# Mamba-2 style sequence mixer followed by a quantized gated feed-forward layer

A Trainium2 kernel in Tile, and a series of changes to it. Each change is traced through the code, then its result is given.

The kernel records every instruction as a `Step` through `Recorder` and then emits them in an order that `issue` computes from a cost model, the ranks, and the slots of its own pools. The work is cut into nine segments: `mixer` normalises, projects, convolves and scans 128 tokens at a time, and `ffn` widens, applies a gated GELU and narrows. Matrix products go to three PSUM pools, `banks_a`, `banks_f` and `banks_d`, with 2, 4 and 2 banks. The packed feed-forward weights are unpacked by bit operations and multiplied by per-column scales, those of `g_pack` and `u_pack` while segment 0 is in the mixer. Waits between engines come from the framework, which follows the accesses to each tile.

## The inputs

The reference program's inputs, by name, type and shape:

~~~text
L0_attn_u: float32 [4, 1024, 256]
L0_attn_in_proj_kernel: float32 [256, 1288]
L0_attn_conv1d_weight: float32 [768, 4]
L0_attn_conv1d_bias: float32 [768]
L0_attn_dt_bias: float32 [8]
L0_attn_A_log: float32 [8]
L0_attn_D: float32 [8]
L0_attn_norm_weight: float32 [512]
L0_attn_out_proj_kernel: float32 [512, 256]
L0_ffn_gate_W_packed: int32 [2048, 128]
L0_ffn_gate_scales: float32 [2048, 8]
L0_ffn_up_W_packed: int32 [2048, 128]
L0_ffn_up_scales: float32 [2048, 8]
L0_ffn_down_W_packed: int32 [256, 1024]
L0_ffn_down_scales: float32 [256, 64]
~~~

## The kernel

This version passes the check below. Parts that the changes do not touch are left out, as marked.

~~~python
import math
from contextlib import ExitStack
import concourse.bass as bass
import concourse.tile as tile
from concourse import mybir
from concourse._compat import with_exitstack
F32 = mybir.dt.float32
I32 = mybir.dt.int32
U8 = mybir.dt.uint8
F8 = mybir.dt.float8e4
AF = mybir.ActivationFunctionType
ALU = mybir.AluOpType
PSUM = bass.MemoryType.PSUM
P = 128
EPS = 1e-5
NB, L, DM = 4, 1024, 256
DI, NH, HD, DS = 512, 8, 64, 128
DPROJ = 2 * DI + 2 * DS + NH
NF = (DI + 2 * DS) // P
SEGS = [(0, 0, 256), (0, 256, 256)] + [(b, 0, 512) for b in range(1, NB)] + \
    [(b, 512, 512) for b in range(NB)]
TMAX = 512
CMAX = TMAX // P
HALF = TMAX // 2
WARM, WARM_FROM = 40, 9000.0
EARLY = 60000.0
FRONT = 2 + 1 + NF
MASKED = -1.0e30
MLP = 2048
NN = MLP // P
C0, C1 = 0.7978845608028654, 0.044715
class View:
    def __init__(self, buf, chain=()):
        self.buf, self.chain = buf, chain
    def __getitem__(self, at):
        return View(self.buf, self.chain + (lambda a: a[at],))
    def rearrange(self, *p, **k):
        return View(self.buf, self.chain + (lambda a: a.rearrange(*p, **k),))
    def bitcast(self, *p):
        return View(self.buf, self.chain + (lambda a: a.bitcast(*p),))
    def unsqueeze(self, *p):
        return View(self.buf, self.chain + (lambda a: a.unsqueeze(*p),))
    def to_broadcast(self, *p):
        return View(self.buf, self.chain + (lambda a: a.to_broadcast(*p),))
    def partition_broadcast(self, *p):
        return View(self.buf, self.chain + (lambda a: a.partition_broadcast(*p),))
    def on(self, slot):
        a = slot
        for f in self.chain:
            a = f(a)
        return a
class Buffer:
    def __init__(self, pool, kind):
        self.pool, self.slot, self.left, self.product = pool, None, 0, None
        self.kind = kind
        self.touched = []
class Pool:
    def __init__(self, slots, ahead=1):
        self.slots, self.ahead = slots, ahead
        self.free = [(0.0, k) for k in range(len(slots))]
        self.waiting, self.full = [], set()
    def get(self, kind=None):
        b = Buffer(self, kind)
        self.waiting.append(b)
        return View(b)
    def may_start(self, b):
        if b.slot is not None:
            return 0.0
        if not self.free:
            return None
        at = 0
        while at < self.ahead and at < len(self.waiting) and self.waiting[at] is not b:
            at += 1
        if at >= self.ahead or at >= len(self.waiting) or (at > 0 and len(self.free) < 2):
            return None
        return min(self.free)[0]
    def take(self, b):
        when, b.slot = min(self.free)
        assert b.kind != "seeded" or b.slot in self.full
        (self.full.add if b.kind else self.full.discard)(b.slot)
        self.free.remove((when, b.slot))
        self.waiting.remove(b)
class Step:
    pass
SLACK = {"SP": 1500.0, **{(e, "PE"): 600.0 for e in ("DVE", "ACT", "POOL")},
# ... lines 86 to 104 left out
class Recorder:
    ENGINES = {"tensor": "PE", "vector": "DVE", "scalar": "ACT", "gpsimd": "POOL", "sync": "SP"}
    def __init__(self, nc):
        self.nc, self.steps, self.key, self.floor = nc, [], None, 0.0
    def __getattr__(self, engine):
        if engine not in self.ENGINES:
            raise AttributeError(engine)
        return Queue(self, engine)
    def add(self, engine, name, args, kwargs):
# ... lines 114 to 155 left out
        st.repeats = any(x == 0 and n > 1 for v in ins for x, n in
                         v.on(v.buf.pool.slots[0]).ap)
        st.pointers = sum(isinstance(kwargs.get(k), View) for k in ("bias", "scale"))
        st.space = [v.on(v.buf.pool.slots[0]).space for v in ins]
        st.bytes = 4
# ... lines 161 to 167 left out
    def width(shape):
        n = 1
        for d in shape[1:]:
            n *= d
        return n
    @staticmethod
    def weigh(st):
        e, n = st.engine, st.n
        if e == "PE":
            cols = Recorder.width(st.shapes[0])
            if st.name == "transpose":
                return max(109.0, cols * 0.42), 220.0
            return 2 * max(109.0, cols * 0.837), 220.0
        if e == "DVE":
            if st.name == "bn_stats":
                return 60 + n * 1.05, 130.0
            if st.name == "tensor_scalar" and bass.MemoryType.PSUM not in st.space:
                return 70 + n * 0.53, 130.0
            return 65 + n * 1.05 + (0 if st.name == "tensor_tensor" else 20), 130.0
        if e == "ACT":
            if st.name == "dma_start":
                return 500.0, 0.0
            acc = 93 if "accum_out" in st.kwargs else 0
            return 110 + n * 0.72 + 75 * st.pointers + acc, 160.0
        if e == "POOL":
            if st.name == "memset":
                return 60 + n * 1.2, 70.0
            if ALU.pow in st.args:
                return 523.0, 70.0
            if st.name == "affine_select":
                return 40 + n * 1.0, 70.0
            return (250 if n < 40 else 60 + n * 1.9), 70.0
        return 60.0, 0.0
    def issue(self, tc, rank, patience):
        steps = self.steps
        follows = [[] for _ in steps]
        for st in steps:
            st.missing = len(st.before)
            st.ready = st.floor
            st.rank = rank(st)
            for b in st.before:
# ... lines 209 to 216 left out
        while len(order) < len(steps):
            best = None
            for e, sts in open_.items():
                when = {}
                for st in sts:
                    starts = [b.pool.may_start(b) for b in st.buffers]
                    if None not in starts:
                        when[st] = max(starts + [st.ready, free[e]])
                if when:
                    first = min(when.values()) + patience(e, min(when.values()))
                    pick = min((st for st in when if when[st] <= first),
                               key=lambda st: (st.rank, st.at))
                    if best is None or when[pick] < best[0]:
                        best = when[pick], pick
            assert best is not None, "the buffers do not suffice"
            t, st = best
            e = st.engine
            st.start = t
            free[e] = t + st.busy * (1.0 if e == "PE" and t < EARLY else 1.0)
            st.end = free[e] + st.after
            if st.name == "dma_start":
# ... lines 238 to 248 left out
            for f in follows[st.at]:
# ... lines 250 to 254 left out
                elif flows:
                    r = st.end
                else:
                    r = st.start
                f.ready = max(f.ready, r)
# ... lines 260 to 263 left out
        with tc.manual_schedule():
            for st in order:
                real = lambda a: a.on(a.buf.pool.slots[a.buf.slot]) if isinstance(a, View) else a
                getattr(getattr(self.nc, st.queue), st.name)(
                    *[real(a) for a in st.args], **{k: real(a) for k, a in st.kwargs.items()})
class Queue:
    def __init__(self, rec, queue):
        self.rec, self.queue = rec, queue
    def __getattr__(self, name):
        def call(*args, **kwargs):
            st = self.rec.add(Recorder.ENGINES[self.queue], name, args, kwargs)
            st.queue = self.queue
            return st
        return call
def rank(st):
    kind, s = st.key
    if kind == "ffn":
        return 25 + 10 * s if st.engine == "PE" else 5
    if kind == "down":
        return 27 + 10 * s
    return {"load": 0, "small": 11, "mix": 10 + 10 * s if s < 2 else 10 * s - 10, "w": 14 + 10 * s, "z": 13, "const": 12,
            "warm": 1000}[kind]
@with_exitstack
def mamba_ffn_kernel(
    ctx: ExitStack,
    tc: tile.TileContext,
    u: bass.AP,
    w_in: bass.AP,
    conv_w: bass.AP,
    conv_b: bass.AP,
    dt_bias: bass.AP,
    a_log: bass.AP,
    d_skip: bass.AP,
    norm_w: bass.AP,
    w_out: bass.AP,
    g_pack: bass.AP,
    g_scale: bass.AP,
    u_pack: bass.AP,
    u_scale: bass.AP,
# ... lines 303 to 305 left out
):
    r = Recorder(tc.nc)
    sb = ctx.enter_context(tc.tile_pool(name="sb", bufs=1))
    psum = ctx.enter_context(tc.tile_pool(name="psum", bufs=1, space=PSUM))
    hbm = ctx.enter_context(tc.tile_pool(name="hbm", bufs=1, space=bass.MemoryType.DRAM))
    def pool(name, shape, k=1, ahead=2, of=None, dtype=F32):
        of = of or sb
        return Pool([of.tile(shape, dtype, name=f"{name}{j}") for j in range(k)], ahead)
    def fixed(name, shape):
        return pool(name, shape).get()
    def given(ap):
        return Pool([ap]).get()
    u, w_in, conv_w, conv_b, dt_bias, a_log, d_skip, norm_w, w_out = map(
        given, (u, w_in, conv_w, conv_b, dt_bias, a_log, d_skip, norm_w, w_out))
    g_pack, g_scale, u_pack, u_scale, d_pack, d_scale, out = map(
        given, (g_pack, g_scale, u_pack, u_scale, d_pack, d_scale, out))
    banks_a = pool("a", [P, 512], 2, 3, psum)
    banks_f = pool("f", [P, 512], 4, 2, psum)
    banks_d = pool("d", [P, 512], 2, 2, psum)
    pools = {
        "x": pool("x", [P, CMAX, DM], 3), "xnT": pool("xnT", [P, 2, TMAX]),
# ... lines 327 to 331 left out
        "xfT": pool("xfT", [P, 2, TMAX], 2), "act": pool("act", [P, HALF], 3, 3),
        "fo": pool("fo", [P, DM], 2), "cst": pool("cst", [CMAX * NH, P], 2),
        "rows": pool("rows", [CMAX * NH, P], 2, of=hbm), "dec": pool("dec", [P, 3 * CMAX * NH], 2),
        "edge": pool("edge", [P, NF, 3], 2), "part": pool("part", [P, NF, 3], 2),
        **{k + who: pool(k + who, shape, 4, 4) for who in "mf"
           for k, shape in (("mv", [P, CMAX, 2]), ("st", [P, 6]), ("rs", [P, CMAX]))},
        "one": pool("one", [P, 1], 24, 8),
        **{k: pool(k, [P, CMAX * NH], 2)
           for k in ("dtv", "dte", "dtz", "dtz2", "dt", "da", "ncs", "dtd")},
    }
    def get(tag):
        return pools[tag].get()
    def rows_of(s):
        b, t0, T = SEGS[s]
        return b * L + t0, T
    shared = {}
    def by_segment(s, tag, cut):
        if s > 1:
            return cut(get(tag), slice(0, SEGS[s][2]))
        if tag not in shared:
            shared[tag] = get(tag)
        return cut(shared[tag], slice(SEGS[s][1], SEGS[s][1] + SEGS[s][2]))
    xs = {}
    def load_x(s):
        r0, T = rows_of(s)
        x = by_segment(s, "x", lambda t, c: t[:, c.start // P : c.stop // P, :])
        r.floor = (0.0, 1500.0, 40000.0)[min(s, 2)]
        r.sync.dma_start(out=x, in_=u[r0 : r0 + T, :].rearrange("(i p) d -> p i d", p=P))
        r.floor = 0.0
        xs[s] = x
    win = fixed("win", [P, 2, DPROJ])
    def load_win(c0, c1, queue=r.sync):
        queue.dma_start(out=win[:, :, c0:c1],
                         in_=w_in[:, c0:c1].rearrange("(k p) m -> p k m", p=P))
    r.key = ("load", 0)
    load_x(0)
    load_win(2 * DI, DPROJ)
    load_win(DI, 2 * DI)
    small_loads = {}
    for name, shape, src in (("dtb", [P, NH], dt_bias), ("aneg", [P, NH], a_log),
                             ("cw", [P, NF, 4], conv_w), ("cb", [P, NF], conv_b),
                             ("dsk", [P, NH], d_skip), ("nw", [P, DI // P], norm_w)):
        t = small_loads[name] = fixed(name, shape)
        if name == "cw":
            src = src.rearrange("p (f k) -> p f k", k=4)
        elif name in ("dtb", "aneg", "dsk"):
            src = src[0].partition_broadcast(P)
        r.sync.dma_start(out=t, in_=src)
    dtb, aneg, cw, cb, dsk, nw = [small_loads[k] for k in ("dtb", "aneg", "cw", "cb", "dsk", "nw")]
    ident = fixed("ident", [P, P])
    r.gpsimd.memset(ident, 0.0)
    r.gpsimd.affine_select(out=ident, in_=ident, compare_op=ALU.not_equal, fill=1.0, base=0,
                           pattern=[[-1, P]], channel_multiplier=1)
    mhalf = fixed("mhalf", [P, CMAX])
    r.gpsimd.memset(mhalf, -0.5)
    r.key = ("const", 0)
    upper = fixed("upper", [P, P])
    r.gpsimd.memset(upper, 1.0)
    r.gpsimd.affine_select(out=upper, in_=upper, compare_op=ALU.is_ge, fill=0.0,
                           base=0, pattern=[[1, P]], channel_multiplier=-1)
    lower = fixed("lower", [P, P])
    r.gpsimd.memset(lower, 1.0)
    r.gpsimd.affine_select(out=lower, in_=lower, compare_op=ALU.is_gt, fill=0.0,
                           base=0, pattern=[[-1, P]], channel_multiplier=1)
    masked = fixed("masked", [P, P])
    r.gpsimd.memset(masked, 0.0)
    r.gpsimd.affine_select(out=masked, in_=masked, compare_op=ALU.is_ge, fill=MASKED,
                           base=0, pattern=[[1, P]], channel_multiplier=-1)
    ones = fixed("ones", [P, P])
    r.gpsimd.memset(ones, 1.0)
    spread = fixed("spread", [8, P])
    r.gpsimd.memset(spread, 1.0)
    r.gpsimd.affine_select(out=spread, in_=spread, compare_op=ALU.is_ge, fill=0.0,
                           base=0, pattern=[[1, P]], channel_multiplier=-16)
    r.gpsimd.affine_select(out=spread, in_=spread, compare_op=ALU.is_ge, fill=0.0,
                           base=15, pattern=[[-1, P]], channel_multiplier=16)
    wo = fixed("wo", [P, DI // P, DM])
    wide = fixed("wide", [P, 4 * MLP])
    wg, wu = [wide[:, j * 2 * MLP : (j + 1) * 2 * MLP].rearrange("p (k n) -> p k n", k=2)
              for j in range(2)]
    nblk = 2 * 7 * HALF
    blocks = [wide[:, j * nblk : (j + 1) * nblk].rearrange("p (m b c) -> p m b c", m=2, b=7)
              for j in range(2)]
    xsum = wide[:, 2 * nblk : 2 * nblk + 4 * HALF].rearrange("p (k c) -> p k c", k=4)
    sums = fixed("sums", [P, 4, HALF])
    stock = pool("stock", [NN // 4, P, 2, 7, HALF], of=hbm).get()
    wd = fixed("wd", [P, 2, MLP])
    state = [fixed(f"state{b}", [P, DI]) for b in range(NB)]
    tails = [fixed(f"tail{b}", [P, NF, 3]) for b in range(NB)]
    big = [fixed(f"big{j}", [P, 2 * MLP]) for j in range(2)]
    def over_heads(v, n):
        return v.unsqueeze(2).to_broadcast([P, NH, n])
    def little(tag, n):
        return get(tag)[:, :n]
    def rstd_of(var, n, factor=1.0):
        v = get("rsm")[:, :n]
        r.gpsimd.tensor_scalar(v, var, factor, EPS * factor, ALU.mult, ALU.add)
        r.gpsimd.tensor_tensor(v, v, mhalf[:, :n], ALU.pow)
        return v
    def stats_of(rows, who="m"):
        n = len(rows)
        mv = get("mv" + who)[:, :n, :]
        for i, row in enumerate(rows):
            st = get("st" + who)
            r.vector.bn_stats(st, row)
            r.vector.bn_aggr(mv[:, i, :], st)
        return mv
    def prepare_small():
        r.scalar.activation(aneg, aneg, AF.Exp)
        r.vector.tensor_scalar_mul(aneg, aneg, -1.0)
        r.floor = 7500.0
        r.vector.tensor_scalar_mul(cw, cw, 0.5)
        r.vector.tensor_scalar_mul(cb, cb, 0.5)
        r.floor = 0.0
    def prepare_z(use):
        load_win(0, DI, r.scalar)
        r.floor = use
        for kk in range(2):
            r.scalar.activation(win[:, kk, 0:DI], win[:, kk, 0:DI], AF.Copy, scale=0.5)
    def prepare_wo(use):
        r.scalar.dma_start(out=wo, in_=w_out.rearrange("(c p) m -> p c m", p=P))
        r.floor = use
        n = DI // P
        mean = fixed("mean", [P, n])
        for c in range(n):
            r.scalar.activation(wo[:, c, :], wo[:, c, :], AF.Identity, scale=nw[:, c : c + 1],
                                accum_out=mean[:, c : c + 1])
        r.gpsimd.tensor_scalar(mean, mean, 1.0 / DM, 0.0, ALU.mult, ALU.add)
        for c in range(n):
            r.gpsimd.tensor_tensor(wo[:, c, :], wo[:, c, :],
                                   mean[:, c : c + 1].to_broadcast([P, DM]), ALU.subtract)
    def unpack(pack, scale, room, dst, queues, spare=None, by_product=False, own=0, use=0.0):
        w, sc = room[:, :MLP].bitcast(I32), room[:, MLP:]
        queues[0].dma_start(out=w, in_=pack)
        if by_product:
            few = dst.rearrange("p k n -> p (k n)")[:8, :MLP]
            queues[1].dma_start(out=few, in_=scale)
        else:
            queues[1].dma_start(out=sc, in_=scale.unsqueeze(1).to_broadcast([8, 16, MLP]))
        r.floor = use
        if spare is None:
            by, lo, hi = [get("th") for _ in range(3)]
        else:
            by, lo, hi = [spare[:, k * 512 : (k + 1) * 512] for k in range(3)]
        sg = get("yo").rearrange("p h c -> p (h c)").bitcast(I32)
        r.scalar.copy(by.bitcast(U8), w.bitcast(U8).rearrange("p (n k) -> p n k", k=4)[:, :, 0])
        by, lo, hi = by.bitcast(I32), lo.bitcast(I32), hi.bitcast(I32)
        r.vector.tensor_scalar(lo, by, 0x07070707, 2, ALU.bitwise_and, ALU.logical_shift_left)
        r.vector.tensor_scalar(sg, by, 4, 0x80808080 - (1 << 32),
                               ALU.logical_shift_left, ALU.bitwise_and)
        r.vector.tensor_tensor(lo, lo, sg, ALU.bitwise_or)
        r.vector.tensor_scalar(hi, by, 2, 0x1C1C1C1C, ALU.logical_shift_right, ALU.bitwise_and)
        r.vector.tensor_scalar(sg, by, 0x80808080 - (1 << 32), None, ALU.bitwise_and)
        r.vector.tensor_tensor(hi, hi, sg, ALU.bitwise_or)
        for q in range(4):
            cols = slice(q * 512, (q + 1) * 512)
            by_column = sc[:, cols]
            if by_product:
                bank = banks_d.get()
                r.tensor.matmul(bank, lhsT=spread, rhs=few[:, cols], start=True, stop=True)
                r.scalar.copy(by_column, bank)
            for par, codes in enumerate((lo, hi)):
                (r.vector if q < own else r.gpsimd).tensor_tensor(
                    dst[:, par, cols], codes.bitcast(F8)[:, cols], by_column, ALU.mult)
    def weight_sums():
        for m, w in enumerate((wg, wu)):
            for b, (kk, c0) in enumerate(((0, 0), (1, 0), (1, MLP // 2))):
                r.sync.dma_start(
                    out=stock[:, :, m, b, :].rearrange("k p c -> p k c"),
                    in_=w[:, kk, c0 : c0 + MLP // 2].rearrange("p (k c) -> p k c", c=HALF))
            for k in range(NN // 4):
                lo = slice(k * HALF, (k + 1) * HALF)
                hi = slice(MLP // 2 + k * HALF, MLP // 2 + (k + 1) * HALF)
                a11, a12, a21, a22 = w[:, 0, lo], w[:, 1, lo], w[:, 0, hi], w[:, 1, hi]
                t = sums
                r.gpsimd.tensor_tensor(t[:, 0, :], a21, a22, ALU.add)
                r.gpsimd.tensor_tensor(t[:, 1, :], t[:, 0, :], a11, ALU.subtract)
                r.gpsimd.tensor_tensor(t[:, 2, :], a11, a21, ALU.subtract)
                r.gpsimd.tensor_tensor(t[:, 3, :], a12, t[:, 1, :], ALU.subtract)
                r.sync.dma_start(out=stock[k, :, m, 3:7, :], in_=t)
    xfT = {}
    def mixer(s):
        b, t0, T = SEGS[s]
        NC = T // P
        W = NC * NH
        v_ = {}
        def ps_a():
            v_["n"] = v_.get("n", 0) + 1
            if s == 0:
                return banks_f.get()
            return (banks_d if s == 1 and v_["n"] % 2 else banks_a).get()
        def norm_in():
            x = v_["x"] = xs[s]
            mv = stats_of([x[:, i, :] for i in range(NC)])
            rs = rstd_of(mv[:, :, 1], NC)
            xnT = v_["xnT"] = by_segment(s, "xnT", lambda t, c: t[:, :, c])
            pT = [ps_a() for kk in range(2)]
            for i in range(NC):
                xn = get("xn")
                r.vector.tensor_scalar(xn, x[:, i, :], mv[:, i, 0:1], rs[:, i : i + 1],
                                        ALU.subtract, ALU.mult)
                for kk in range(2):
                    r.tensor.transpose(pT[kk][:, i * P : (i + 1) * P],
                                        xn[:, kk * P : (kk + 1) * P], ident)
            for kk in range(2):
                r.scalar.copy(xnT[:, kk, :], pT[kk][:, :T])
        def step_sizes():
            xnT = v_["xnT"]
            pdt = ps_a()
            for i in range(NC):
                for kk in range(2):
                    r.tensor.matmul(pdt[:, i * NH : (i + 1) * NH],
                                     lhsT=xnT[:, kk, i * P : (i + 1) * P],
                                     rhs=win[:, kk, DPROJ - NH : DPROJ],
# ... lines 546 to 551 left out
            r.vector.scalar_tensor_tensor(e, v, -1.0, v, ALU.mult, ALU.max)
            r.scalar.activation(e, e, AF.Exp, scale=-1.0)
            z = little("dtz", W)
            r.vector.tensor_scalar(z, e, 2.0, None, ALU.add)
            r.vector.reciprocal(z, z)
            r.vector.tensor_tensor(z, z, e, ALU.mult)
            z2 = little("dtz2", W)
            r.vector.tensor_tensor(z2, z, z, ALU.mult)
            r.vector.tensor_scalar(e, z2, 1.0 / 17.0, None, ALU.mult)
            for k in (15, 13, 11, 9, 7, 5, 3):
                r.vector.scalar_tensor_tensor(e, e, 1.0 / k, z2, ALU.add, ALU.mult)
            r.vector.scalar_tensor_tensor(e, e, 1.0, z, ALU.add, ALU.mult)
            r.vector.tensor_scalar(e, e, 2.0, None, ALU.mult)
            dt = v_["dt"] = little("dt", W)
            r.vector.scalar_tensor_tensor(dt, v, 0.0, e, ALU.max, ALU.add)
            da = v_["da"] = little("da", W)
            r.vector.tensor_tensor(da.rearrange("p (i h) -> p i h", h=NH),
                                    dt.rearrange("p (i h) -> p i h", h=NH),
                                    aneg.unsqueeze(1).to_broadcast([P, NC, NH]), ALU.mult)
        def decays():
            dt, da = v_["dt"], v_["da"]
            if s > 0:
                pct = ps_a()
                r.tensor.matmul(pct[:W, :P], lhsT=da, rhs=upper, start=True, stop=True)
                cst = get("cst")[:W, :]
                r.scalar.copy(cst, pct[:W, :P])
                rows = v_["rows"] = get("rows")[:W, :]
                r.sync.dma_start(out=rows, in_=cst)
            pcs = ps_a()
            for j, m in enumerate((upper, lower, ones)):
                r.tensor.matmul(pcs[:, j * W : (j + 1) * W], lhsT=m, rhs=da,
                                 start=True, stop=True)
            dec = get("dec")[:, : 3 * W]
            r.scalar.activation(dec, pcs[:, : 3 * W], AF.Exp)
            dec = v_["dec"] = dec.rearrange("p (a w) -> p a w", a=3)
            ncs = v_["ncs"] = little("ncs", W)
            r.vector.tensor_scalar(ncs, pcs[:, :W], -1.0, None, ALU.mult)
            dtd = v_["dtd"] = little("dtd", W)
            r.vector.tensor_tensor(dtd, dt, dec[:, 1, :], ALU.mult)
        def carried():
# ... lines 592 to 597 left out
            for k in range(3):
                n = 3 - k
                to = part if k else edge
                r.gpsimd.tensor_tensor(to[:, :, :n], tail[:, :, k:],
                                        cw[:, :, k : k + 1].to_broadcast([P, NF, n]), ALU.mult)
# ... lines 603 to 605 left out
        def features(f):
            xnT, xc = v_["xnT"], v_["xc"]
            pp = ps_a()
            for kk in range(2):
                r.tensor.matmul(pp[:, :T], lhsT=win[:, kk, DI + f * P : DI + (f + 1) * P],
                                 rhs=xnT[:, kk, :], start=(kk == 0), stop=(kk == 1))
            h = xc[:, f, :]
            r.scalar.activation(h, pp[:, :T], AF.Identity, scale=cw[:, f, 3:4],
                                 bias=cb[:, f : f + 1])
            if t0 + T < L:
                r.scalar.copy(tails[b][:, f, :], pp[:, T - 3 : T])
            if t0 > 0:
                r.vector.tensor_tensor(h[:, 0:3], h[:, 0:3], v_["edge"][:, f, :], ALU.add)
# ... lines 619 to 625 left out
        def inner(i):
            if i == 0 and s + 1 < len(SEGS) and s + 1 not in xs:
                load_x(s + 1)
            xnT, xc = v_["xnT"], v_["xc"]
            tok = slice(i * P, (i + 1) * P)
            hs = slice(i * NH, (i + 1) * NH)
            last = t0 + T == L and i == NC - 1
            n = f"{s}_{i}"
            e_ = v_["e", i] = get("e")
            if s == 0:
                raw = []
                for h in range(NH):
                    if h % 4 == 0:
                        bank = banks_a.get()
                        for k in range(4):
                            r.tensor.matmul(bank[:, k * P : (k + 1) * P], lhsT=ident, rhs=masked,
                                            start=(k == 0), stop=False, skip_group_check=True)
                    raw.append(bank[:, h % 4 * P : (h % 4 + 1) * P])
                    j = i * NH + h
                    r.tensor.matmul(raw[h], lhsT=v_["da"][:, j : j + 1].to_broadcast([P, P]),
                                    rhs=upper, start=False, stop=True, skip_group_check=True)
            else:
                r.sync.dma_start(out=e_, in_=v_["rows"][hs, :].partition_broadcast(P))
                r.gpsimd.affine_select(out=e_, in_=e_, compare_op=ALU.is_ge, fill=MASKED, base=0,
                                        pattern=[[0, NH], [1, P]], channel_multiplier=-1)
                raw = [e_[:, h, :] for h in range(NH)]
            for h in range(NH):
                j = i * NH + h
                r.scalar.activation(e_[:, h, :], raw[h], AF.Exp, bias=v_["ncs"][:, j : j + 1])
            px = ps_a()
            for f in range(4):
                r.tensor.transpose(px[:, f * P : (f + 1) * P], xc[:, f, tok], ident)
            xt = get("xt")
            r.scalar.copy(xt, px)
            xt = xt.rearrange("p (h c) -> p h c", c=HD)
            xdt = v_["xdt", i] = get("xdt")
            r.vector.tensor_tensor(xdt, xt, over_heads(v_["dt"][:, hs], HD), ALU.mult)
            if not last:
                xw = v_["xw", i] = get("xw")
                r.vector.tensor_tensor(xw, xt, over_heads(v_["dtd"][:, hs], HD), ALU.mult)
            y = v_["y", i] = get("y")
            r.gpsimd.tensor_tensor(y, xt, over_heads(dsk, HD), ALU.mult)
            pgb = ps_a()
            r.tensor.matmul(pgb[:, :P], lhsT=xc[:, 4, tok], rhs=xc[:, 5, tok],
                             start=True, stop=True)
            r.tensor.transpose(pgb[:, P : 2 * P], xc[:, 4, tok], ident)
            bt = v_["bt", i] = get("bt")
            r.scalar.copy(bt, pgb[:, P : 2 * P])
            r.vector.tensor_tensor(e_, e_, pgb[:, :P].unsqueeze(1).to_broadcast([P, NH, P]),
                                    ALU.mult)
        def gate(i):
            xnT = v_["xnT"]
            tok = slice(i * P, (i + 1) * P)
            pz = ps_a()
            for kk in range(2):
                r.tensor.matmul(pz, lhsT=xnT[:, kk, tok], rhs=win[:, kk, 0:DI],
                                 start=(kk == 0), stop=(kk == 1))
            sz = v_["sz", i] = get("sz")
            r.scalar.activation(sz, pz, AF.Tanh)
            r.vector.scalar_tensor_tensor(sz, sz, 1.0, pz, ALU.add, ALU.mult)
        def scan(i):
# ... lines 687 to 691 left out
            n = f"{s}_{i}"
            e_, xdt, y = v_["e", i], v_["xdt", i], v_["y", i]
            if not first:
                po = ps_a()
                r.tensor.matmul(po, lhsT=xc[:, 5, tok], rhs=state[b], start=True, stop=True)
                yo = get("yo")
                r.vector.tensor_tensor(yo, po.rearrange("p (h c) -> p h c", c=HD),
# ... lines 699 to 716 left out
        def gated(i):
            n = f"{s}_{i}"
            yf = v_["y", i].rearrange("p h c -> p (h c)")
            sz = v_["sz", i]
            r.vector.tensor_tensor(yf, yf, sz, ALU.mult)
            ssq = v_["ssq", i] = get("one")
            r.scalar.activation(sz, yf, AF.Square, accum_out=ssq)
            pyT = ps_a()
            for c in range(4):
                r.tensor.transpose(pyT[:, c * P : (c + 1) * P], yf[:, c * P : (c + 1) * P], ident)
            yT = v_["yT", i] = get("yT")
            r.scalar.copy(yT, pyT)
# ... lines 729 to 750 left out
        def turned(i):
            if i == 0:
                xfT[s] = by_segment(s, "xfT", lambda t, c: t[:, :, c])
            pfT = ps_a()
            for kk in range(2):
                r.tensor.transpose(pfT[:, kk * P : (kk + 1) * P], v_["xf", i][:, kk, :], ident)
            r.scalar.copy(xfT[s][:, :, i * P : (i + 1) * P],
                           pfT[:, : 2 * P].rearrange("p (k t) -> p k t", k=2))
# ... lines 759 to 773 left out
    def gelu(a, g):
        r.scalar.activation(a, g, AF.Square, scale=math.sqrt(C1))
        r.vector.scalar_tensor_tensor(a, a, 1.0, g, ALU.add, ALU.mult)
        r.scalar.activation(a, a, AF.Tanh, scale=C0)
        r.vector.scalar_tensor_tensor(a, a, 1.0, g, ALU.add, ALU.mult)
    def ffn(s):
        b, t0, T = SEGS[s]
        r0, _ = rows_of(s)
        NC = T // P
# ... lines 783 to 790 left out
        def widen(n):
            cols = slice(n * P, (n + 1) * P)
            bank = banks_f.get("full")
            for m, w in enumerate((wg, wu)):
                for kk in range(2):
                    r.tensor.matmul(bank[:, m * T : (m + 1) * T], lhsT=w[:, kk, cols],
                                    rhs=xfT[s][:, kk, :], start=(m == 0 and kk == 0),
                                    stop=(kk == 1), skip_group_check=True)
            a = get("act")
            gelu(a, bank[:, :T])
            r.vector.tensor_tensor(at[:, n, :], a, bank[:, T : 2 * T], ALU.mult)
        def fetch(k):
            r.sync.dma_start(out=blocks[k % 2], in_=stock[k])
        def token_sums():
            x = xfT[s]
            t = v_["sums"] = xsum
            b11, b12 = x[:, 0, :HALF], x[:, 0, HALF:]
            b21, b22 = x[:, 1, :HALF], x[:, 1, HALF:]
            r.vector.tensor_tensor(t[:, 0, :], b12, b11, ALU.subtract)
            r.vector.tensor_tensor(t[:, 1, :], b22, t[:, 0, :], ALU.subtract)
            r.vector.tensor_tensor(t[:, 2, :], b22, b12, ALU.subtract)
            r.vector.tensor_tensor(t[:, 3, :], b21, t[:, 1, :], ALU.subtract)
            v_["raw"] = b11, b21, b22
        def product(m, j, out, blk, x, start=False):
            r.tensor.matmul(out, lhsT=blocks[j // 2 % 2][:, m, blk, j % 2 * P : j % 2 * P + P],
                            rhs=x, start=start, stop=True, skip_group_check=True)
        def seven(m, j, c22=None):
            b11, b21, b22 = v_["raw"]
            t1, t2, t3, t4 = [v_["sums"][:, k, :] for k in range(4)]
# ... lines 820 to 835 left out
        def widen_pair(j):
            g = big[1][:, j % 2 * 2 * TMAX : (j % 2 + 1) * 2 * TMAX]
            a = big[1][:, (j % 2 + 2) * 2 * TMAX : (j % 2 + 3) * 2 * TMAX]
            one, two = seven(0, j, g[:, HALF : 2 * HALF])
            r.scalar.copy(g[:, :HALF], one[:, :HALF])
            r.scalar.copy(g[:, TMAX:], two)
            gelu(a, g)
            one, two = seven(1, j)
            r.vector.tensor_tensor(at[j % 4][:, :TMAX], a[:, :TMAX], one, ALU.mult)
            r.vector.tensor_tensor(at[j % 4][:, TMAX:], a[:, TMAX:], two, ALU.mult)
        def narrow(tiles):
            r.key = ("down", s)
            if not tiles[0]:
                v_["pd"] = [banks_d.get() for i in range(0, NC, 2)]
            for i in range(NC):
                pd = v_["pd"][i // 2][:, i % 2 * DM : (i % 2 + 1) * DM]
                for n in tiles:
                    tt, par = divmod(n, 2)
                    r.tensor.matmul(pd, lhsT=inter[n][i], rhs=wd[:, par, tt * DM : (tt + 1) * DM],
                                    start=(n == 0 and i % 2 == 0), stop=(n == NN - 1),
                                    skip_group_check=True)
            r.key = ("ffn", s)
        def finish(i):
            x = xs[s]
            pd = v_["pd"][i // 2][:, i % 2 * DM : (i % 2 + 1) * DM]
            om = stats_of([pd], "f")
            q = get("rsf")[:, 0:1]
            r.gpsimd.tensor_scalar(q, om[:, 0, 1:2], 1.0, EPS * 2.0 ** -10, ALU.mult, ALU.add)
            r.gpsimd.tensor_tensor(q, q, mhalf[:, 0:1], ALU.pow)
            o = get("fo")
            r.vector.tensor_scalar(o, pd, om[:, 0, 0:1], q, ALU.subtract, ALU.mult)
            r.gpsimd.tensor_tensor(o, o, x[:, i, :], ALU.add)
            r.sync.dma_start(out=out[r0 + i * P : r0 + (i + 1) * P, :], in_=o)
        if s < 2:
            steps = [lambda n=n: widen(n) for n in range(NN)]
            steps += [lambda n=n: narrow((n,)) for n in range(NN)]
        else:
            steps = [token_sums]
            for j in range(NN // 2):
                if j % 2 == 0:
                    steps.append(lambda k=j // 2: fetch(k))
                steps.append(lambda j=j: widen_pair(j))
                steps.append(lambda j=j: narrow((j, j + 8)))
        return steps + [lambda i=i: finish(i) for i in range(NC)]
    r.key = ("small", 0)
    prepare_small()
    ns = len(SEGS)
    mix = [mixer(s) for s in range(ns)]
    def do(kind, s, steps):
        for step in steps:
            r.key = (kind, s)
            step()
    r.key = ("warm", 0)
    idle = banks_f.get("full")
    for k in range(WARM):
        r.floor = WARM_FROM + k * 220.0
        r.tensor.matmul(idle[:, k % 4 * P : (k % 4 + 1) * P], lhsT=ident, rhs=ident,
                        start=(k == 0), stop=True, skip_group_check=True)
    r.floor = 0.0
    do("mix", 0, mix[0][:FRONT])
    r.key, r.floor = ("w", 0), 2500.0
    unpack(u_pack, u_scale, big[1], wu, (r.scalar, r.scalar), wd[:, 1, :], use=14000.0)
    r.key, r.floor = ("w", 0), 2500.0
    unpack(g_pack, g_scale, big[0], wg, (r.scalar, r.scalar), wd[:, 0, :], True, 2, use=18000.0)
    r.key, r.floor = ("z", 0), 2500.0
    prepare_z(18000.0)
    r.key, r.floor = ("z", 0), 2500.0
    prepare_wo(22000.0)
    r.floor = 0.0
    load_x(1)
    do("mix", 0, mix[0][FRONT:])
    do("mix", 1, mix[1][:FRONT])
    do("mix", 1, mix[1][FRONT:])
    for s in range(ns):
        steps = ffn(s)
        if s == 0:
            do("ffn", 0, steps[:4])
            r.key, r.floor = ("w", 1), 40000.0
            unpack(d_pack, d_scale, big[1], wd, (r.sync, r.sync), use=64000.0)
            r.floor = 0.0
            steps = steps[4:]
        do("ffn", s, steps)
        if s == 0:
            r.key, r.floor = ("w", 2), 75000.0
            weight_sums()
            r.floor = 0.0
        if s + 2 < ns:
            do("mix", s + 2, mix[s + 2])
    r.issue(tc, rank, lambda e, at: 150.0 if at < EARLY else 30.0)
def kernel(**inputs):
    import numpy as np
# ... lines 927 to 929 left out
    def by_feature(a):
        k = a.reshape(a.shape[0] // P, P, -1)
        return k.transpose(1, 0, 2).reshape(P, -1)
    def by_row(a):
        return a.reshape(MLP // 256, P, 2, -1).transpose(3, 0, 2, 1).reshape(-1, MLP)
    def by_tile(a):
        return a.reshape(8, -1, DM).transpose(1, 0, 2).reshape(-1, MLP)
    ins = [
        ("u", g["L0_attn_u"].reshape(NB * L, DM)),
# ... lines 939 to 955 left out
    for name, a in ins:
        a = np.ascontiguousarray(a)
        arrays[f"in_{name}_dram"] = a
        args.append(nc.dram_tensor(f"in_{name}_dram", a.shape, mybir.dt.from_np(a.dtype),
                                   kind="ExternalInput").ap())
    args.append(nc.dram_tensor("out_dram", (NB * L, DM), F32, kind="ExternalOutput").ap())
# ... lines 962 to 966 left out
~~~

## The check

Each version is built for the chip and then run in the instruction-level simulator with its race detector on. The run must end, and the outputs must be finite and agree with the reference within bounds. A version can fail by a data race (a PSUM bank conflict among them), a semaphore race, a deadlock, NaN or inf, wrong values, a read of memory that it has not written, or a refusal by the build. The simulator fills memory that was never written with NaN and refuses most reads of bytes that still belong to an earlier tile. Tile gives a tile its slot at its first write; tiles of one tag take their slots in the order in which the code first writes them, while other ready work may be reordered; a deadlock over slots is found when the kernel is built.

## Change 1, to the kernel above

~~~diff
--- before.py
+++ after.py
@@ -22,7 +22,6 @@
 TMAX = 512
 CMAX = TMAX // P
 HALF = TMAX // 2
-WARM, WARM_FROM = 40, 9000.0
 EARLY = 60000.0
 FRONT = 2 + 1 + NF
 MASKED = -1.0e30
@@ -281,8 +280,7 @@
         return 25 + 10 * s if st.engine == "PE" else 5
     if kind == "down":
         return 27 + 10 * s
-    return {"load": 0, "small": 11, "mix": 10 + 10 * s if s < 2 else 10 * s - 10, "w": 14 + 10 * s, "z": 13, "const": 12,
-            "warm": 1000}[kind]
+    return {"load": 0, "small": 11, "mix": 10 + 10 * s if s < 2 else 10 * s - 10, "w": 14 + 10 * s, "z": 13, "const": 12}[kind]
 @with_exitstack
 def mamba_ffn_kernel(
     ctx: ExitStack,
@@ -355,7 +353,7 @@
     def load_x(s):
         r0, T = rows_of(s)
         x = by_segment(s, "x", lambda t, c: t[:, c.start // P : c.stop // P, :])
-        r.floor = (0.0, 1500.0, 40000.0)[min(s, 2)]
+        r.floor = (0.0, 12000.0, 30000.0)[min(s, 2)]
         r.sync.dma_start(out=x, in_=u[r0 : r0 + T, :].rearrange("(i p) d -> p i d", p=P))
         r.floor = 0.0
         xs[s] = x
@@ -376,7 +374,7 @@
             src = src.rearrange("p (f k) -> p f k", k=4)
         elif name in ("dtb", "aneg", "dsk"):
             src = src[0].partition_broadcast(P)
-        r.sync.dma_start(out=t, in_=src)
+        r.scalar.dma_start(out=t, in_=src)
     dtb, aneg, cw, cb, dsk, nw = [small_loads[k] for k in ("dtb", "aneg", "cw", "cb", "dsk", "nw")]
     ident = fixed("ident", [P, P])
     r.gpsimd.memset(ident, 0.0)
@@ -384,7 +382,6 @@
                            pattern=[[-1, P]], channel_multiplier=1)
     mhalf = fixed("mhalf", [P, CMAX])
     r.gpsimd.memset(mhalf, -0.5)
-    r.key = ("const", 0)
     upper = fixed("upper", [P, P])
     r.gpsimd.memset(upper, 1.0)
     r.gpsimd.affine_select(out=upper, in_=upper, compare_op=ALU.is_ge, fill=0.0,
@@ -460,12 +457,11 @@
         for c in range(n):
             r.gpsimd.tensor_tensor(wo[:, c, :], wo[:, c, :],
                                    mean[:, c : c + 1].to_broadcast([P, DM]), ALU.subtract)
-    def unpack(pack, scale, room, dst, queues, spare=None, by_product=False, own=0, use=0.0):
+    def unpack(pack, scale, room, dst, queues, spare=None, by_product=False, use=0.0):
         w, sc = room[:, :MLP].bitcast(I32), room[:, MLP:]
         queues[0].dma_start(out=w, in_=pack)
         if by_product:
-            few = dst.rearrange("p k n -> p (k n)")[:8, :MLP]
-            queues[1].dma_start(out=few, in_=scale)
+            queues[1].dma_start(out=sc[:8, :], in_=scale)
         else:
             queues[1].dma_start(out=sc, in_=scale.unsqueeze(1).to_broadcast([8, 16, MLP]))
         r.floor = use
@@ -487,11 +483,10 @@
             cols = slice(q * 512, (q + 1) * 512)
             by_column = sc[:, cols]
             if by_product:
-                bank = banks_d.get()
-                r.tensor.matmul(bank, lhsT=spread, rhs=few[:, cols], start=True, stop=True)
-                r.scalar.copy(by_column, bank)
+                by_column = banks_d.get()
+                r.tensor.matmul(by_column, lhsT=spread, rhs=sc[:8, cols], start=True, stop=True)
             for par, codes in enumerate((lo, hi)):
-                (r.vector if q < own else r.gpsimd).tensor_tensor(
+                (r.vector if by_product else r.gpsimd).tensor_tensor(
                     dst[:, par, cols], codes.bitcast(F8)[:, cols], by_column, ALU.mult)
     def weight_sums():
         for m, w in enumerate((wg, wu)):
@@ -636,7 +631,7 @@
                 raw = []
                 for h in range(NH):
                     if h % 4 == 0:
-                        bank = banks_a.get()
+                        bank = banks_d.get()
                         for k in range(4):
                             r.tensor.matmul(bank[:, k * P : (k + 1) * P], lhsT=ident, rhs=masked,
                                             start=(k == 0), stop=False, skip_group_check=True)
@@ -885,18 +880,11 @@
         for step in steps:
             r.key = (kind, s)
             step()
-    r.key = ("warm", 0)
-    idle = banks_f.get("full")
-    for k in range(WARM):
-        r.floor = WARM_FROM + k * 220.0
-        r.tensor.matmul(idle[:, k % 4 * P : (k % 4 + 1) * P], lhsT=ident, rhs=ident,
-                        start=(k == 0), stop=True, skip_group_check=True)
-    r.floor = 0.0
     do("mix", 0, mix[0][:FRONT])
     r.key, r.floor = ("w", 0), 2500.0
     unpack(u_pack, u_scale, big[1], wu, (r.scalar, r.scalar), wd[:, 1, :], use=14000.0)
     r.key, r.floor = ("w", 0), 2500.0
-    unpack(g_pack, g_scale, big[0], wg, (r.scalar, r.scalar), wd[:, 0, :], True, 2, use=18000.0)
+    unpack(g_pack, g_scale, big[0], wg, (r.scalar, r.scalar), wd[:, 0, :], True, use=18000.0)
     r.key, r.floor = ("z", 0), 2500.0
     prepare_z(18000.0)
     r.key, r.floor = ("z", 0), 2500.0
~~~

The change drops the warm-up, moves segment 0's masked head banks to `banks_d`, lets VectorE read the spread scales from PSUM, and shifts load queues, floors and constant ranks. Two things are to be checked: whether each `by_column` bank keeps its scales until both products, all on VectorE, have read it, and whether the two `banks_d` slots serve `unpack`, `inner` and `ps_a` without a stall.

For each of four `q` under `by_product`, `unpack` calls `banks_d.get()`, and one matmul with `start=True` writes 512 fp32 columns, which is one bank. Its input `sc[:8, cols]` lies in `room[:, MLP:]`, apart from the codes in `room[:, :MLP]`. Both `par` products run on VectorE with `codes` in SBUF, so each has one PSUM input. `take` removes the slot from `free`, and a later matmul into the bank waits for the reads issued before it. The scales stay for both products.

`may_start` serves the head of `waiting` whenever a slot is free, and the second only when two are. Scale banks need `lo` and `hi`; head banks need `ncs`, which segment 0 computes through `banks_f`. Neither needs another `banks_d` slot to finish, `ps_a` takes the pool for segment 1 alone, as before the change, and `narrow` asks for at most two.

The moved head bank keeps its mask. By the Trainium skill, "PSUM — Partial Sum Buffer", the seed with `start=(k == 0)` clears the bank's bits, the next three overwrite, and the `da` matmuls add. `Exp` sees -1.0e30 below the diagonal and gives 0.

Verdict: it passes the check.

Result: the version passed the check.

## Change 2, on top of change 1

This one passes the check and is taken as given; a later change starts from it.

~~~diff
--- before.py
+++ after.py
@@ -189,8 +189,6 @@
             acc = 93 if "accum_out" in st.kwargs else 0
             return 110 + n * 0.72 + 75 * st.pointers + acc, 160.0
         if e == "POOL":
-            if st.name == "memset":
-                return 60 + n * 1.2, 70.0
             if ALU.pow in st.args:
                 return 523.0, 70.0
             if st.name == "affine_select":
@@ -353,7 +351,7 @@
     def load_x(s):
         r0, T = rows_of(s)
         x = by_segment(s, "x", lambda t, c: t[:, c.start // P : c.stop // P, :])
-        r.floor = (0.0, 12000.0, 30000.0)[min(s, 2)]
+        r.floor = (0.0, 26000.0, 40000.0)[min(s, 2)]
         r.sync.dma_start(out=x, in_=u[r0 : r0 + T, :].rearrange("(i p) d -> p i d", p=P))
         r.floor = 0.0
         xs[s] = x
@@ -374,7 +372,7 @@
             src = src.rearrange("p (f k) -> p f k", k=4)
         elif name in ("dtb", "aneg", "dsk"):
             src = src[0].partition_broadcast(P)
-        r.scalar.dma_start(out=t, in_=src)
+        r.sync.dma_start(out=t, in_=src)
     dtb, aneg, cw, cb, dsk, nw = [small_loads[k] for k in ("dtb", "aneg", "cw", "cb", "dsk", "nw")]
     ident = fixed("ident", [P, P])
     r.gpsimd.memset(ident, 0.0)
@@ -382,6 +380,7 @@
                            pattern=[[-1, P]], channel_multiplier=1)
     mhalf = fixed("mhalf", [P, CMAX])
     r.gpsimd.memset(mhalf, -0.5)
+    r.key = ("const", 0)
     upper = fixed("upper", [P, P])
     r.gpsimd.memset(upper, 1.0)
     r.gpsimd.affine_select(out=upper, in_=upper, compare_op=ALU.is_ge, fill=0.0,
~~~

## Change 3, on top of change 2

~~~diff
--- before.py
+++ after.py
@@ -189,6 +189,8 @@
             acc = 93 if "accum_out" in st.kwargs else 0
             return 110 + n * 0.72 + 75 * st.pointers + acc, 160.0
         if e == "POOL":
+            if st.name == "memset":
+                return 60 + n * 1.2, 70.0
             if ALU.pow in st.args:
                 return 523.0, 70.0
             if st.name == "affine_select":
@@ -631,9 +633,6 @@
                 for h in range(NH):
                     if h % 4 == 0:
                         bank = banks_d.get()
-                        for k in range(4):
-                            r.tensor.matmul(bank[:, k * P : (k + 1) * P], lhsT=ident, rhs=masked,
-                                            start=(k == 0), stop=False, skip_group_check=True)
                     raw.append(bank[:, h % 4 * P : (h % 4 + 1) * P])
                     j = i * NH + h
                     r.tensor.matmul(raw[h], lhsT=v_["da"][:, j : j + 1].to_broadcast([P, P]),
~~~

The change restores the `memset` cost and removes the four matmuls that write `masked` into each segment 0 head bank, leaving the `da` matmuls with `start=False`. Two things are to be checked: whether each `raw[h]` holds only its own `da` product, whatever `banks_d` held before, and whether the entries of `e_` that `masked` covered are zero when multiplied by `pgb`.

The `da` matmuls into `raw[h]` keep `start=False`, and no matmul with `start=True` now comes between the bank's earlier use and them. By the Trainium skill, "PSUM — Partial Sum Buffer", such a matmul adds where an earlier matmul left the bit set. `unpack` makes four requests on `banks_d`, each written over all 512 columns, and segment 0's `inner` makes four more. With two slots, at most two of these eight find a slot no matmul has used. Later head banks add onto old scales or old sums, which is a fault in the values, visible only against the reference.

`Exp` adds `ncs`, so for column c < row p the exponent is a sum of up to 127 positive steps, plus that remainder. `masked` no longer has a reader, and the `s == 0` branch has no `affine_select`. fp32 `Exp` leaves its range near 88.7, which 127 steps of 0.7 pass. Where the sum does so, the activation writes inf into `e_` below the diagonal, and nothing clears it before the multiply by `pgb`. This is met during the run, before any comparison of outputs.

Verdict: it produces NaN or inf.

Result: the version produced NaN or inf.

~~~text
NonfiniteError: dt.float32@d1_70_set+256:[[512, 128], [1, 128]]_acted has 1480 nonfinite elements, 9.033203125%
~~~

## Change 4, to the kernel above

~~~diff
--- before.py
+++ after.py
@@ -485,14 +485,9 @@
         r.vector.tensor_tensor(hi, hi, sg, ALU.bitwise_or)
         for q in range(4):
             cols = slice(q * 512, (q + 1) * 512)
-            by_column = sc[:, cols]
-            if by_product:
-                bank = banks_d.get()
-                r.tensor.matmul(bank, lhsT=spread, rhs=few[:, cols], start=True, stop=True)
-                r.scalar.copy(by_column, bank)
             for par, codes in enumerate((lo, hi)):
                 (r.vector if q < own else r.gpsimd).tensor_tensor(
-                    dst[:, par, cols], codes.bitcast(F8)[:, cols], by_column, ALU.mult)
+                    dst[:, par, cols], codes.bitcast(F8)[:, cols], sc[:, cols], ALU.mult)
     def weight_sums():
         for m, w in enumerate((wg, wu)):
             for b, (kk, c0) in enumerate(((0, 0), (1, 0), (1, MLP // 2))):
@@ -570,13 +565,12 @@
                                     aneg.unsqueeze(1).to_broadcast([P, NC, NH]), ALU.mult)
         def decays():
             dt, da = v_["dt"], v_["da"]
-            if s > 0:
-                pct = ps_a()
-                r.tensor.matmul(pct[:W, :P], lhsT=da, rhs=upper, start=True, stop=True)
-                cst = get("cst")[:W, :]
-                r.scalar.copy(cst, pct[:W, :P])
-                rows = v_["rows"] = get("rows")[:W, :]
-                r.sync.dma_start(out=rows, in_=cst)
+            pct = ps_a()
+            r.tensor.matmul(pct[:W, :P], lhsT=da, rhs=upper, start=True, stop=True)
+            cst = get("cst")[:W, :]
+            r.scalar.copy(cst, pct[:W, :P])
+            rows = v_["rows"] = get("rows")[:W, :]
+            r.sync.dma_start(out=rows, in_=cst)
             pcs = ps_a()
             for j, m in enumerate((upper, lower, ones)):
                 r.tensor.matmul(pcs[:, j * W : (j + 1) * W], lhsT=m, rhs=da,
~~~

The change removes the `spread` matmul and copy from `unpack`, so all products read `sc`, and makes `decays` compute and store `rows` for segment 0 too. Two things are to be checked: whether `sc` in `big[0]` holds the scales on all 128 partitions when the `g_pack` products read it, and whether the `cst`, `rows` and `banks_f` slots that segment 0 now takes are released for later users.

For `g_pack`, `room` is `big[0]` and `by_product` is true. The codes go by DMA to `room[:, :MLP]`. The scales go by DMA to `few`, which is `dst.rearrange("p k n -> p (k n)")[:8, :MLP]`: eight partitions of `wg`, not of `big[0]`. In the printed code the only writer of `sc = room[:, MLP:]` on this path was `r.scalar.copy(by_column, bank)`, which the change removes along with the matmul that spread eight rows to 128. The broadcast DMA into `sc` stands in the `else` branch, which this call does not take. All eight products now read `sc[:, cols]`, 2048 columns on 128 partitions that nothing has written. The first product issued reads memory never written.

In `decays`, segment 0 has `W` = 16. `pct` takes one of four `banks_f` slots, and `cst` and `rows` each take one of two. `pct` is read by the copy, `cst` by the store, and `rows` by nobody, since `inner` reads `v_["rows"]` only when `s` is not 0. None of these steps waits for a second slot of its pool, so this place holds; the unwritten scales decide.

Verdict: it reads memory that it has not written, or goes out of bounds.

Result: the version read memory that it had not written, or went out of bounds.

~~~text
RuntimeError: Attempt to read data for sbuf tensor big00_210 (id: 142) accessed memory that's uninitialized
~~~
